# A change to a kernel

A Trainium2 kernel in raw Bass. Each change is traced through the code before it is run; then its result is given, and at the end why.

## The inputs

From the reference program:

~~~python
kernel_name = 'mk_vit_tower_cls_d1_tok_img768_r4_37ea9d'
~~~

The reference program's inputs, by name, type and shape:

~~~text
x: float32 [8, 3, 128, 128]
cls_tok: float32 [1, 1, 192]
L0_tok_patch_w: float32 [192, 3, 16, 16]
L0_tok_patch_b: float32 [192]
L0_tok_ln_g: float32 [192]
L0_tok_ln_b: float32 [192]
L0_tok_qkv_w: float32 [192, 576]
L0_tok_qkv_b: float32 [576]
L0_tok_proj_w: float32 [192, 192]
L0_tok_proj_b: float32 [192]
L0_tok_ff1_w: float32 [192, 768]
L0_tok_ff1_b: float32 [768]
L0_tok_ff2_w: float32 [768, 192]
L0_tok_ff2_b: float32 [192]
L0_attn_qkv_w: float32 [576, 192]
L0_attn_proj_w: float32 [192, 192]
L0_attn_proj_b: float32 [192]
L0_attn_rand_matrix: float32 [12, 16, 32]
L0_ffn_norm1_w: float32 [192]
L0_ffn_norm1_b: float32 [192]
L0_ffn_qkv_w: float32 [576, 192]
L0_ffn_qkv_b: float32 [576]
L0_ffn_proj_w: float32 [192, 192]
L0_ffn_proj_b: float32 [192]
L0_ffn_norm2_w: float32 [192]
L0_ffn_norm2_b: float32 [192]
L0_ffn_w_gate: float32 [192, 8]
L0_ffn_W1: float32 [8, 192, 768]
L0_ffn_b1: float32 [8, 768]
L0_ffn_W2: float32 [8, 768, 192]
L0_ffn_b2: float32 [8, 192]
~~~

## The kernel

This version passes the check below. Parts that the changes do not touch are left out, as marked.

~~~python
from contextlib import ExitStack
import numpy as np
import concourse.bass as bass
from concourse import mybir
F32 = mybir.dt.float32
F32R = mybir.dt.float32r
ALU = mybir.AluOpType
ACT = mybir.ActivationFunctionType
AXX = mybir.AxisListType.X
IMAGES = 8
PATCHES = 64
TOKENS = PATCHES + 1
D = 192
CH = 96
KC = D // CH
HEADS = 12
HD = D // HEADS
# ... lines 18 to 23 stand in the diff
GROUPS = 2
GI = IMAGES // GROUPS
ALL = IMAGES * TOKENS
NG = GI * TOKENS
GATE_ROWS = 104
GATE_TILES = ALL // GATE_ROWS
EPS = 1e-5
DENOM_EPS = 1e-12
# ... lines 32 to 40 stand in the diff
    with ctx:
        def sem(name):
# ... lines 43 to 48 left out
        def place(name, shape, at, dt=F32):
            return nc.alloc_sbuf_tensor_at(name, shape, dt, offset=at)
# ... lines 51 to 57 stand in the diff
        mean_w = own("mean_w", [CH, CH])
        cols96 = own("cols96", [CH, 2 * len(COLS96)])
        cols128 = own("cols128", [128, sum(w for _, w in COLS128)])
        w_gate = own("w_gate", [CH, KC, EXPERTS])
        b2 = own("b2", [EXPERTS, D])
        proj_b_eff = own("proj_b_eff", [CH, 2, KC])
        eps_col = own("eps_col", [CH, 1])
        eps_eps_col = own("eps_eps_col", [CH, 1])
# ... lines 66 to 77 stand in the diff
        nrm = own("nrm", [CH, KC, ALL])
        at_xc = reserve(4 * KC * ALL)
        at_sq = reserve(4 * KC * ALL)
        at_z = reserve(4 * KC * ALL)
        xc = place("xc", [CH, KC, ALL], at_xc)
# ... lines 83 to 88 left out
        ffo = nrm
        x1 = xp
        at_s1 = reserve(4 * (2 * KC * HIDDEN + 2 * FC * D))
        tok_off = [at_s1]
        def tok_place(name, shape):
            t = place(name, shape, tok_off[0])
            tok_off[0] += 4 * int(np.prod(shape[1:]))
# ... lines 96 to 108 stand in the diff
        at_u = reserve(4 * 4 * FC * ALL)
# ... lines 110 to 116 stand in the diff
        eprob = place("eprob", [TOKENS, HEADS, TOKENS], at_u + 3136)
        probT = place("probT", [TOKENS, HEADS, TOKENS], at_u + 6272)
        fq = place("fq", [128, HC, ALL], at_u + 4 * FC * ALL)
        fk = place("fk", [128, HC, ALL], at_u + 4 * FC * ALL + 4 * HC * ALL)
        flin = place("flin", [128, 2, NG], at_u + 4 * FC * ALL + 8 * HC * ALL)
        hg = place("hg", [128, FC, ALL], at_u)
        hh = place("hh", [128, FC, ALL], at_u + 4 * FC * ALL, F32R)
        hl = place("hl", [128, FC, ALL], at_u + 4 * 2 * FC * ALL, F32R)
# ... lines 125 to 131 stand in the diff
        kfeat = own("kfeat", [TOKENS, HC * 128])
        kvbd = own("kvbd", [128, HC, 128])
        w1f = own("w1f", [CH, KC, HIDDEN])
        w2f = own("w2f", [128, FC, D])
        n1, n2 = 4 * KC * HIDDEN, 4 * FC * D
# ... lines 137 to 154 left out
        ps = ctx.enter_context(nc.psum_tensor("ps", [128, 8, 512], F32))
# ... lines 156 to 165 left out
        loaded = {name: sem(f"loaded_{name}") for name, _ in loads}
# ... lines 167 to 176 left out
        ln_log = sem("ln_log")
# ... lines 178 to 186 left out
        ff2_taken = sem("ff2_taken")
        cls_set = sem("cls_set")
        q_ready = sem("q_ready")
        q_taken = sem("q_taken")
        k_ready = sem("k_ready")
        k_taken = sem("k_taken")
        q_copied = sem("q_copied")
        x_copied = sem("x_copied")
        s_ready = sem("s_ready")
        max_ready = sem("max_ready")
        sub_done = sem("sub_done")
        exp_done = sem("exp_done")
        pt_ready = sem("pt_ready")
        pt_taken = sem("pt_taken")
        v_ready = sem("v_ready")
# ... lines 202 to 206 left out
        o_done = sem("o_done")
        pbe_ready = sem("pbe_ready")
        pbe_done = sem("pbe_done")
        proj_ready = sem("proj_ready")
        proj_taken = sem("proj_taken")
        f_ready = sem("f_ready")
        f_lin = sem("f_lin")
        f_done = sem("f_done")
        qf_ready = sem("qf_ready")
        qf_done = sem("qf_done")
        kl_ready = sem("kl_ready")
# ... lines 218 to 221 left out
        perf_vready = sem("perf_vready")
# ... lines 223 to 226 left out
        perf_odone = sem("perf_odone")
# ... lines 228 to 245 left out
        e1_gelu = sem("e1_gelu")
# ... lines 247 to 255 left out
        def cols(g, tokens):
            return slice(g * GI * tokens, (g + 1) * GI * tokens)
        def mean_bank(n, g):
            return 4 * (n % 2) + 2 * g
        def var_bank(n, g):
# ... lines 261 to 269 stand in the diff
                k = slice(2 * i, 2 * i + 2)
                sp.dma_start(patch_w[:, k], dram["patch_w"][:, k]).then_inc(loaded[f"patch_w{i}"], 16)
# ... lines 272 to 299 left out
            for g in range(GROUPS):
                sp.wait_ge(out_ready, g + 1)
                sp.dma_start(out[:, :, cols(g, TOKENS)], outbuf[:, :, cols(g, TOKENS)]).then_inc(stored, 16)
# ... lines 303 to 314 stand in the diff
                one(0)
                rest()
                with pool.Fori(1, IMAGES) as b:
                    one(b)
            def lo1(s, u):
                pool.wait_ge(w1_hi, u + 1)
                nc.gpsimd.tensor_tensor(w1l[s][:], w1f[:], w1h[s][:].bitcast(F32), ALU.subtract).then_inc(w1_lo, 1)
# ... lines 322 to 340 stand in the diff
                nc.gpsimd.tensor_tensor(xl[:, :, c], nrm[:, :, c], xh[:, :, c].bitcast(F32),
                                        ALU.subtract).then_inc(xl_ready, 1)
# ... lines 343 to 352 left out
        def _(act):
# ... lines 354 to 359 left out
            def twice_scale(n, T, g):
                c = cols(g, T)
                act.wait_ge(ln_var, GROUPS * n + g + 1)
                nc.scalar.activation(rstd2[:, c], ps[0:CH, var_bank(n, g), 0:GI * T], ACT.Ln,
                                     scale=1.0 + EPS, bias=eps_eps_col[:, 0:1]).then_inc(twice_log, 1)
                act.wait_ge(twice_log, g + 1)
                nc.scalar.activation(rstd2[:, c], rstd2[:, c], ACT.Exp, scale=-0.5).then_inc(twice_rstd, 1)
            def scale(n, T, g):
                c, v = cols(g, T), GROUPS * n + g + 1
                act.wait_ge(ln_var, v)
                nc.scalar.activation(rstd[:, c], ps[0:CH, var_bank(n, g), 0:GI * T], ACT.Ln,
                                     bias=eps_col[:, 0:1]).then_inc(ln_log, 1)
                act.wait_ge(ln_log, v)
                nc.scalar.activation(rstd[:, c], rstd[:, c], ACT.Exp, scale=-0.5).then_inc(ln_rstd, 1)
            def gelus(f):
                for g in range(GROUPS):
                    for m in range(FC):
                        t = (f * GROUPS + g) * FC + m
                        act.wait_ge(ff1_ready, t + 1)
                        nc.scalar.activation(hid[:, m, cols(g, PATCHES)], ps[:, FF1_0 + t % 4, 0:GI * PATCHES],
# ... lines 380 to 390 stand in the diff
                    act.wait_ge(sub_done, n + 1)
                    act.wait_ge(pt_ready, n)
                    nc.scalar.activation(eprob[0:T, :, 0:T], prob[0:T, :, 0:T], ACT.Exp,
                                         scale=SCALE).then_inc(exp_done, 1)
                def take_v(b):
                    n = IMAGES * a + b
                    act.wait_ge(v_ready, n + 1)
                    nc.scalar.copy(vpad[0:T, :, 0:HD],
                                   ps[0:T, VB, 0:D].rearrange("p (h d) -> p h d", d=HD)).then_inc(v_taken, 1)
                def take_pt(b):
                    n = IMAGES * a + b
                    act.wait_ge(pt_ready, n + 1)
                    half = HEADS // 2
                    for j in range(2):
                        last = nc.scalar.copy(
                            probT[0:T, half * j:half * (j + 1), 0:T],
                            ps[0:T, PT0 + j, 0:half * T].rearrange("p (h t) -> p h t", t=T))
                    last.then_inc(pt_taken, 1)
                def reciprocal(b):
                    n = IMAGES * a + b
                    act.wait_ge(den_ready, n + 1)
                    nc.scalar.activation(lden[:, :, 0:T], den[:, :, 0:T], ACT.Ln).then_inc(den_log, 1)
                    act.wait_ge(den_log, n + 1)
                    nc.scalar.activation(rden[:, :, 0:T], lden[:, :, 0:T], ACT.Exp,
                                         scale=-1.0).then_inc(rden_ready, 1)
                exp(0)
                take_v(0)
                take_pt(0)
                with act.Fori(1, IMAGES) as b:
                    exp(b)
                    reciprocal(b - 1)
                    take_v(b)
                    take_pt(b)
                reciprocal(IMAGES - 1)
# ... lines 425 to 438 left out
                scale(0, PATCHES, g)
# ... lines 440 to 446 stand in the diff
            act.wait_ge(w1_loaded, 16)
            nc.scalar.copy(w1h[0][:], w1f[:]).then_inc(w1_hi, 1)
            def feature_input(t):
                act.wait_ge(f_ready, t + 1)
                if t >= 2:
                    act.wait_ge(f_done, t - 1)
                nc.scalar.activation(flin[:, t % 2, :], ps[:, t % 4, 0:NG], ACT.Identity,
                                     scale=col("feat_mul", 0), bias=col("feat_add", 0)).then_inc(f_lin, 1)
# ... lines 455 to 476 left out
            def key_features(b):
                act.wait_ge(kl_ready, b + 1)
                nc.scalar.activation(kfeat[:], ps[0:TOKENS, KLB, 0:HC * 128], ACT.Exp).then_inc(kf_done, 1)
                act.wait_ge(perf_vready, b + 1)
# ... lines 481 to 487 left out
            take_kv(IMAGES - 1)
# ... lines 489 to 491 left out
            squares(2, TOKENS, 1)
# ... lines 493 to 499 stand in the diff
                scale(3, TOKENS, g)
# ... lines 501 to 512 left out
            def gelu(u, m):
# ... lines 514 to 522 stand in the diff
                        rounded(u - 1, m)
# ... lines 524 to 533 left out
            for m in range(FC):
                if m >= FC - 2:
                    act.wait_ge(hidden_read, EXPERTS // 2 - 1 + m - (FC - 2))
                rounded(EXPERTS - 1, m)
        @block.vector
        def _(dve):
            def centre_tokens(n, T, src, g):
                dve.wait_ge(ln_mean, GROUPS * n + g + 1)
                mean = ps[0:CH, mean_bank(n, g), 0:GI * T].unsqueeze(1).to_broadcast([CH, KC, GI * T])
                c = cols(g, T)
                nc.vector.tensor_tensor(xc[:, :, c], src[:, :, c], mean, ALU.subtract).then_inc(ln_xc, 1)
            def scale_tokens(n, T, g, dst=z, by=rstd, ready=ln_rstd, turn=None):
                dve.wait_ge(ready, GROUPS * n + g + 1 if turn is None else turn)
                dve.wait_ge(ln_xc, GROUPS * n + g + 1)
                c = cols(g, T)
                nc.vector.tensor_tensor(dst[:, :, c], xc[:, :, c], by[:, c].unsqueeze(1).to_broadcast(
                    [CH, KC, GI * T]), ALU.mult).then_inc(ln_z, 1)
            def affine(n, g, w, b, dst, done):
                dve.wait_ge(ln_z, GROUPS * n + g + 1)
                for c in range(KC):
                    last = nc.vector.tensor_scalar(dst[:, c, cols(g, TOKENS)], z[:, c, cols(g, TOKENS)],
                                                   vec(w, c), vec(b, c), ALU.mult, ALU.add)
# ... lines 556 to 584 stand in the diff
                    dve.wait_ge(o_ready, n1)
                    o = ps[:, OB, 0:HC * T].rearrange("p (c t) -> p c t", t=T)
                    nc.vector.stream_shuffle(den[:, :, 0:T], o, shuffle).then_inc(den_ready, 1)
# ... lines 588 to 598 stand in the diff
            def take_proj(p, T, g, m, fn):
                dve.wait_ge(proj_ready, 4 * p + 2 * g + m + 1)
# ... lines 601 to 608 stand in the diff
            nc.vector.memset(eps_eps_col[:], EPS * EPS)
# ... lines 610 to 633 left out
            def take_ff2(f, g, m, fn):
                dve.wait_ge(ff2_ready, 4 * f + 2 * g + m + 1)
                fn(g, m, cols(g, PATCHES), ps[0:CH, 2 * g + m, 0:GI * PATCHES]).then_inc(ff2_taken, 1)
            for g in range(GROUPS):
                for m in range(KC):
# ... lines 639 to 653 stand in the diff
            nc.vector.tensor_copy(h_img[:, :, :, 0],
                                  vec("cls").unsqueeze(2).to_broadcast([CH, KC, IMAGES])).then_inc(cls_set, 1)
            def take_tokens(g, m):
                take_ff2(1, g, m, lambda g, m, c, p: nc.vector.scalar_tensor_tensor(
                    h_img[:, m, GI * g:GI * (g + 1), 1:TOKENS], p.rearrange("p (b t) -> p b t", t=PATCHES),
                    vec("tok_ff2_b", m), x1[:, m, c].rearrange("p (b t) -> p b t", t=PATCHES),
                    ALU.add, ALU.add))
            def feature(t):
# ... lines 662 to 664 left out
                nc.vector.tensor_tensor(dst[:, c % HC, cols(g, TOKENS)], flin[:, t % 2, :],
                                        ps[:, t % 4, 0:NG], ALU.mult).then_inc(f_done, 1)
# ... lines 667 to 678 left out
            def normalise(n):
                dve.wait_ge(consts_set, 4)
                dve.wait_ge(perf_oready, n)
                o = ps[:, POB, 0:HC * TOKENS].rearrange("p (c t) -> p c t", t=TOKENS)
                nc.vector.stream_shuffle(den[:], o, shuffle).then_inc(perf_den, 1)
                dve.wait_ge(perf_den, n)
                nc.vector.tensor_scalar(rden[:], den[:], DENOM_EPS, None, ALU.max).then_inc(clamp_done, 1)
                dve.wait_ge(clamp_done, n)
                nc.vector.reciprocal(lden[:], rden[:]).then_inc(perf_rden, 1)
                dve.wait_ge(perf_rden, n)
                nc.vector.tensor_tensor(oT[:, :, bass.ds((n - 1) * TOKENS, TOKENS)], o, lden[:],
                                        ALU.mult).then_inc(perf_odone, 1)
            def take_perf_proj(g, m):
                take_proj(1, TOKENS, g, m, lambda m, c, p: nc.vector.scalar_tensor_tensor(
                    h[:, m, c], p, vec("perf_proj_b", m), h[:, m, c], ALU.add, ALU.add))
            with dve.Fori(1, IMAGES) as n:
# ... lines 695 to 720 stand in the diff
                affine(3, g, "n2_w", "n2_b", nrm, aff)
                affine(3, g, "n2_w", "n2_b", xh, xh_ready)
                if g == 0:
                    centre_tokens(3, TOKENS, xp, 1)
            nc.vector.tensor_tensor(h[:], h[:], xp[:], ALU.add).then_inc(base_ready, 1)
            steps = [0]
            def step(ins):
                steps[0] += 1
                ins.then_inc(gchain, 1)
                dve.wait_ge(gchain, steps[0])
# ... lines 731 to 756 left out
            nc.vector.tensor_copy(gates_T[:, n:ALL], ps[0:EE, 6, 0:GATE_ROWS]).then_inc(gt_taken, 1)
            for g in range(GROUPS):
                dve.wait_ge(g0_ready, g + 1)
                nc.vector.tensor_copy(gate_b[0][:, cols(g, TOKENS)], ps[:, 4 + 3 * g, 0:NG]).then_inc(g0_taken, 1)
            def gate(t, m, s):
                dve.wait_ge(e1_gelu, t + 1)
                nc.vector.tensor_tensor(gh[m % 2][:], hg[:, m, :], gate_b[s][:], ALU.mult).then_inc(gated, 1)
            def iteration(u, s, turn, last=False):
                for m in range(FC):
# ... lines 766 to 770 left out
                    elif not last:
                        dve.wait_ge(g_loaded[1 - s], 16 * (turn + 1))
# ... lines 773 to 791 left out
        def _(pe):
            def product(dst, pairs):
                for i, (lhsT, rhs) in enumerate(pairs):
                    last = nc.tensor.matmul(dst, lhsT, rhs, start=i == 0, stop=i == len(pairs) - 1)
                return last
            def means(n, T, src, g):
                product(ps[0:CH, mean_bank(n, g), 0:GI * T],
                        [(mean_w[:], src[:, k, cols(g, T)]) for k in range(KC)]).then_inc(ln_mean, 1)
            def variances(n, T, g):
# ... lines 801 to 813 stand in the diff
                variances(n, T, 1)
            def feed_forward(f, src, wait_src):
# ... lines 816 to 824 left out
            def ff2_tile(f, g, m):
                pe.wait_ge(ff1_gelu, (f * GROUPS + g + 1) * FC)
                product(ps[0:CH, 2 * g + m, 0:GI * PATCHES],
                        [(ff2_w[:, k, m * CH:(m + 1) * CH], hid[:, k, cols(g, PATCHES)])
# ... lines 829 to 846 stand in the diff
                pe.wait_ge(x_copied, IMAGES * k + b + 1)
                if not (isinstance(b, int) and before + b == 0):
# ... lines 849 to 864 stand in the diff
                    if not (isinstance(n, int) and n == 0):
                        pe.wait_ge(v_taken, n)
                    product(ps[0:T, VB, 0:D],
                            [(x_img[:, c, 0:T], wv[blk][:, c, :]) for c in range(KC)]).then_inc(v_ready, 1)
                def transposes(n):
                    have("ident")
                    pe.wait_ge(exp_done, n + 1)
# ... lines 872 to 878 left out
                def output_free(n1):
                    if not (isinstance(n1, int) and n1 == 1):
                        pe.wait_ge(o_done, n1 - 1)
                def weigh(n1):
# ... lines 883 to 885 left out
                    for i in range(HEADS):
                        c, j = divmod(i, HPC)
# ... lines 888 to 910 stand in the diff
                output_free(first + IMAGES)
                weigh(first + IMAGES)
            def project(p, blk, T, g, m):
                product(ps[0:CH, proj_bank(p, g, m), 0:GI * T],
                        [(wo[blk][:, c, m * CH:(m + 1) * CH], oT[:, c, cols(g, T)])
                         for c in range(HC)]).then_inc(proj_ready, 1)
# ... lines 917 to 939 left out
            for g in range(GROUPS):
                for m in range(KC):
                    ff2_tile(0, g, m)
# ... lines 943 to 951 stand in the diff
            feed_forward(1, x1, lambda g: pe.wait_ge(proj_taken, 2 * (g + 1)))
            ff2_tile(1, 0, 0)
            ff2_tile(1, 0, 1)
            have("perf_wq", "perf_wk", "rand_w", "perf_wv", "perf_wo")
            def feature_product(t):
                g, c = divmod(t, 2 * HC)
                if t >= 4:
                    pe.wait_ge(f_done, t - 3)
                w = wq["perf"] if c < HC else wk["perf"]
                o = (c % HC) * 128
                product(ps[:, t % 4, 0:NG], [(w[:, k, o:o + 128], nrm[:, k, cols(g, TOKENS)])
                                             for k in range(KC)]).then_inc(f_ready, 1)
            def first_features():
                pe.wait_ge(ln_z, GROUPS + 1)
# ... lines 966 to 972 stand in the diff
                feature_product(t)
            for g in range(GROUPS):
                pe.wait_ge(f_done, 2 * HC * g + HC)
                for c in range(HC):
# ... lines 977 to 979 left out
                    product(ps[:, 4 + t % 2, 0:NG],
                            [(rand_w[:, c, :], fq[:, c, cols(g, TOKENS)])]).then_inc(qf_ready, 1)
            def key_logits(b):
                pe.wait_ge(q_copied, IMAGES + b + 1)
# ... lines 984 to 987 left out
                last.then_inc(kl_ready, 1)
# ... lines 989 to 997 left out
            def perf_out(b):
                pe.wait_ge(kv_taken, b + 1)
                if not (isinstance(b, int) and b == 0):
                    pe.wait_ge(perf_odone, b)
# ... lines 1002 to 1005 left out
            pe.wait_ge(f_done, 2 * GROUPS * HC)
# ... lines 1007 to 1018 left out
            pe.wait_ge(perf_odone, GI)
            project(1, "perf", TOKENS, 0, 0)
            project(1, "perf", TOKENS, 0, 1)
            perf_out(IMAGES - 1)
            have("ffn_wq", "ffn_wk", "ffn_wv", "ffn_wo", "w_gate", "b2")
# ... lines 1024 to 1039 stand in the diff
                                   [(nrm[:, k, t * GATE_ROWS:(t + 1) * GATE_ROWS], w_gate[:, k, :])
                                    for k in range(KC)])
                return last
# ... lines 1043 to 1050 stand in the diff
                pe.wait_ge(gchain, 13)
                for t in range(GATE_TILES):
                    bank, o = (5, t * GATE_ROWS) if t < 4 else (6, 0)
                    last = nc.tensor.transpose(ps[0:EXPERTS, bank, o:o + GATE_ROWS], gates[:, t, :],
# ... lines 1055 to 1067 left out
            def first_layer(u, s, m):
                t = FC * u + m
                if not (isinstance(t, int) and t < 2):
                    pe.wait_ge(e1_gelu, t - 1)
# ... lines 1072 to 1119 left out
            second_layer(EXPERTS - 2, 0, FC - 1).then_inc(hidden_read, 1)
            pe.wait_ge(w2_lo, EXPERTS)
            for m in range(FC):
                second_layer(EXPERTS - 1, 1, m, last_expert=True)
def positions():
# ... lines 1125 to 1127 left out
    table = np.zeros((PATCHES, D), np.float32)
    table[:, 0::2] = np.sin(angle)
    table[:, 1::2] = np.cos(angle)
    return table
# ... lines 1132 to 1143 stand in the diff
        return rows(out.reshape(HEADS * PAD, D), 128)
    def pad_vec(v):
        out = np.zeros((HEADS, PAD), np.float32)
        out[:, :HD] = v.reshape(HEADS, HD)
        return out.reshape(HC, 128).T
    o = {}
    x = a["x"].reshape(IMAGES, 3, 8, 16, 8, 16)
    o["patches"] = rows(x.transpose(1, 3, 5, 0, 2, 4).reshape(HIDDEN, IMAGES * PATCHES), 128)
    o["patch_w"] = rows(a["L0_tok_patch_w"].reshape(D, HIDDEN).T, 128)
    o["ff1_w"] = rows(a["L0_tok_ff1_w"], CH)
    o["ff2_w"] = rows(a["L0_tok_ff2_w"], 128)
# ... lines 1155 to 1162 stand in the diff
    for i in range(HEADS):
        c, j = divmod(i, HPC)
        r[c, j, :HD, j] = a["L0_attn_rand_matrix"][i]
        r[c, j, HD:, j] = 1.0
# ... lines 1167 to 1169 left out
    o["w1"] = a["L0_ffn_W1"].reshape(EXPERTS, KC, CH, HIDDEN).transpose(0, 2, 1, 3)
    o["w2"] = a["L0_ffn_W2"].reshape(EXPERTS, FC, 128, D).transpose(0, 2, 1, 3)
    v96 = {"patch_b": a["L0_tok_patch_b"], "tok_ln_g": a["L0_tok_ln_g"], "tok_ln_b": a["L0_tok_ln_b"],
           "tok_ff2_b": a["L0_tok_ff2_b"], "tok_proj_b": a["L0_tok_proj_b"],
# ... lines 1174 to 1179 stand in the diff
            "b1": a["L0_ffn_b1"].reshape(EXPERTS * FC, 128).T,
# ... lines 1181 to 1192 stand in the diff
    o["mean_w"] = np.full((CH, CH), 1.0 / D, np.float32)
    return {k: np.ascontiguousarray(v, dtype=np.float32) for k, v in o.items()}
# ... lines 1195 to 1206 left out
~~~

## The check

Each version is built for the chip and then run in the instruction-level simulator with its race detector on. The run must end, and the outputs must be finite and agree with the reference within bounds. A version can fail by a data race, a semaphore race, a deadlock, NaN or inf, wrong values, a read of memory that it has not written, or a refusal by the build. The simulator fills memory that was never written with NaN and refuses most reads of bytes that still belong to an earlier tile.

## Change 1, to the kernel above

~~~diff
--- before.py
+++ after.py
@@ -18,6 +18,7 @@
 PAD = 32
 HPC = 128 // PAD
 HC = HEADS // HPC
+HQ = HEADS // KC
 HIDDEN = 768
 FC = HIDDEN // 128
 EXPERTS = 8
@@ -32,9 +33,8 @@
 FEATURES = 2 * HD
 SCALE = float(HD) ** -0.5
 COLS96 = ["patch_b", "tok_ln_g", "tok_ln_b", "tok_ff2_b", "tok_proj_b", "perf_proj_b",
-          "n1_w", "n1_b", "ffn_proj_b", "n2_w", "n2_b", "cls"]
-COLS128 = [("tok_ff1_b", FC), ("tok_q_b", HC), ("tok_k_b", HC), ("tok_v_b", HC),
-           ("ffn_q_b", HC), ("ffn_k_b", HC), ("ffn_v_b", HC), ("b1", EXPERTS * FC),
+          "n1_w", "n1_b", "ffn_proj_b", "n2_w", "n2_b", "cls", "tok_q_b", "tok_k_b", "ffn_q_b", "ffn_k_b"]
+COLS128 = [("tok_ff1_b", FC), ("tok_v_b", HC), ("ffn_v_b", HC), ("b1", EXPERTS * FC),
            ("feat_add", 1), ("feat_mul", 1)]
 def build_tower(nc, dram, out):
     ctx = ExitStack()
@@ -51,7 +51,7 @@
         def own(name, shape, dt=F32):
             return place(name, shape, reserve(4 * int(np.prod(shape[1:]))), dt)
         ident = own("ident", [128, 128])
-        headmask = own("headmask", [128, HPC])
+        headmask = own("headmask", [CH, HQ])
         earlier = own("earlier", [128, EXPERTS, EXPERTS])
         pos = own("pos", [CH, KC, PATCHES])
         pos_b = own("pos_b", [CH, KC, PATCHES])
@@ -66,12 +66,11 @@
         def vec(name, c=None):
             i = 2 * COLS96.index(name)
             return cols96[:, i:i + KC] if c is None else cols96[:, i + c:i + c + 1]
+        def place128(name):
+            return sum(w for _, w in COLS128[:[n for n, _ in COLS128].index(name)])
         def col(name, j):
-            i = 0
-            for n, w in COLS128:
-                if n == name:
-                    return cols128[:, i + j:i + j + 1]
-                i += w
+            i = place128(name) + j
+            return cols128[:, i:i + 1]
         h = own("h", [CH, KC, ALL])
         x2 = own("x2", [CH, KC, ALL])
         xp = own("xp", [CH, KC, ALL])
@@ -96,13 +95,14 @@
             return t
         ff1_w = tok_place("ff1_w", [CH, KC, HIDDEN])
         ff2_w = tok_place("ff2_w", [128, FC, D])
-        wq = {"tok": tok_place("tok_wq", [CH, KC, HC * 128])}
-        wk = {"tok": tok_place("tok_wk", [CH, KC, HC * 128])}
+        wq = {"tok": tok_place("tok_wq", [CH, KC, D])}
+        wk = {"tok": tok_place("tok_wk", [CH, KC, D])}
         wv = {"tok": tok_place("tok_wv", [CH, KC, D])}
         wo = {"tok": tok_place("tok_wo", [128, HC, D])}
         for blk in ("perf", "ffn"):
-            wq[blk] = own(f"{blk}_wq", [CH, KC, HC * 128])
-            wk[blk] = own(f"{blk}_wk", [CH, KC, HC * 128])
+            width = HC * 128 if blk == "perf" else D
+            wq[blk] = own(f"{blk}_wq", [CH, KC, width])
+            wk[blk] = own(f"{blk}_wk", [CH, KC, width])
             wv[blk] = own(f"{blk}_wv", [CH, KC, D])
             wo[blk] = own(f"{blk}_wo", [128, HC, D])
         rand_w = own("rand_w", [128, HC, 128])
@@ -110,7 +110,8 @@
         patches = place("patches", [128, FC, IMAGES * PATCHES], at_u + 4 * FC * ALL)
         patch_w = place("patch_w", [128, FC, D], at_u + 4 * 2 * FC * ALL)
         hid = place("hid", [128, FC, IMAGES * PATCHES], at_u)
-        kbd = place("kbd", [128, HC, HPC, ALL], at_u + 4 * FC * ALL)
+        kbd = place("kbd", [CH, KC, HQ, ALL], at_u + 4 * FC * ALL)
+        qS = place("qS", [CH, KC, ALL], at_u + 4 * 3 * FC * ALL)
         qT = place("qT", [128, HC, ALL], at_u + 4 * 3 * FC * ALL)
         oT = place("oT", [128, HC, ALL], at_u + 4 * 3 * FC * ALL + 4 * HC * ALL)
         prob = place("prob", [TOKENS, HEADS, TOKENS], at_u)
@@ -125,7 +126,7 @@
         q_img = own("q_img", [128, HC, TOKENS])
         x_img = own("x_img", [CH, KC, TOKENS])
         vpad = own("vpad", [TOKENS, HEADS, PAD])
-        rowmax = own("rowmax", [TOKENS, HEADS])
+        rowmax = own("rowmax", [TOKENS, 2, HEADS])
         den = own("den", [128, HC, TOKENS])
         rden = own("rden", [128, HC, TOKENS])
         lden = own("lden", [128, HC, TOKENS])
@@ -261,9 +262,8 @@
             return 4 * (n % 2) + 2 * g + 1
         def proj_bank(p, g, m):
             return 4 * (p % 2) + 2 * g + m
-        PATCH0, FF1_0, Q0, K0, PT0, VB, OB = 4, 4, 4, 6, 3, 5, 6
+        PATCH0, FF1_0, Q0, K0, PT0, VB, OB = 4, 4, 4, 6, 4, 6, 7
         KLB, PVB, KVB, POB = 0, 1, 2, 3
-        BIASB, BIASC = 3, 510
         @block.sync
         def _(sp):
             for i in range(PS):
@@ -303,12 +303,12 @@
             sp.wait_ge(stored, 16 * GROUPS)
         @block.gpsimd
         def _(pool):
-            def copies(T, q_src, x_src, q_read, x_read, before, rest):
+            def copies(T, q_dst, q_src, x_src, q_read, x_read, before, rest):
                 def one(b):
                     n = before + b
                     if not (isinstance(n, int) and n == 0):
                         pool.wait_ge(q_read, n)
-                    nc.gpsimd.tensor_copy(q_img[:, :, 0:T], q_src[:, :, bass.ds(b * T, T)]).then_inc(q_copied, 1)
+                    nc.gpsimd.tensor_copy(q_dst[:, :, 0:T], q_src[:, :, bass.ds(b * T, T)]).then_inc(q_copied, 1)
                     if not (isinstance(n, int) and n == 0):
                         pool.wait_ge(x_read, n)
                     nc.gpsimd.tensor_copy(x_img[:, :, 0:T], x_src[:, :, bass.ds(b * T, T)]).then_inc(x_copied, 1)
@@ -322,19 +322,21 @@
             def lo2(s, u):
                 pool.wait_ge(w2_hi, u + 1)
                 nc.gpsimd.tensor_tensor(w2l[s][:], w2f[:], w2h[s][:].bitcast(F32), ALU.subtract).then_inc(w2_lo, 1)
-            pool.wait_ge(q_taken, HC)
-            copies(PATCHES, qT, ffo, s_ready, v_ready, 0, lambda: pool.wait_ge(q_taken, GROUPS * HC))
+            q_half = q_img[0:CH, 0:KC, :]
+            pool.wait_ge(q_taken, KC)
+            copies(PATCHES, q_half, qS, ffo, s_ready, v_ready, 0, lambda: pool.wait_ge(q_taken, GROUPS * KC))
             lo1(0, 0)
             pool.wait_ge(f_done, 2 * HC)
-            copies(TOKENS, fk, nrm, kl_ready, perf_vready, 0, lambda: pool.wait_ge(f_done, 2 * GROUPS * HC))
+            copies(TOKENS, q_img[:], fk, nrm, kl_ready, perf_vready, 0, lambda: pool.wait_ge(f_done, 2 * GROUPS * HC))
             for g in range(GROUPS):
                 c = cols(g, TOKENS)
                 pool.wait_ge(ln_rstd, 2 * GROUPS + g + 1)
                 nc.gpsimd.tensor_tensor(x2[:, :, c], xc[:, :, c],
                                         rstd[:, c].unsqueeze(1).to_broadcast([CH, KC, NG]),
                                         ALU.mult).then_inc(x2_ready, 1)
-            pool.wait_ge(q_taken, GROUPS * HC + HC)
-            copies(TOKENS, qT, nrm, s_ready, v_ready, IMAGES, lambda: pool.wait_ge(q_taken, 2 * GROUPS * HC))
+            pool.wait_ge(q_taken, GROUPS * KC + KC)
+            copies(TOKENS, q_half, qS, nrm, s_ready, v_ready, IMAGES,
+                   lambda: pool.wait_ge(q_taken, 2 * GROUPS * KC))
             for g in range(GROUPS):
                 c = cols(g, TOKENS)
                 pool.wait_ge(xh_ready, g + 1)
@@ -380,11 +382,11 @@
                                              ACT.Gelu_apprx_tanh, bias=col("tok_ff1_b", m)).then_inc(ff1_gelu, 1)
             def take_q(a, T, bias, tiles):
                 for i in tiles:
-                    g, c = divmod(i, HC)
-                    t = a * GROUPS * HC + i
+                    g, c = divmod(i, KC)
+                    t = a * GROUPS * KC + i
                     act.wait_ge(q_ready, t + 1)
-                    nc.scalar.activation(qT[:, c, cols(g, T)], ps[:, Q0 + t % 2, 0:GI * T], ACT.Identity,
-                                         bias=col(bias, c)).then_inc(q_taken, 1)
+                    nc.scalar.activation(qS[:, c, cols(g, T)], ps[0:CH, Q0 + t % 2, 0:GI * T], ACT.Identity,
+                                         bias=vec(bias, c)).then_inc(q_taken, 1)
             def attention(a, T):
                 def exp(b):
                     n = IMAGES * a + b
@@ -440,7 +442,7 @@
             act.wait_ge(loaded["cols128"], 16)
             gelus(0)
             exp_and_log()
-            take_q(0, PATCHES, "tok_q_b", range(GROUPS * HC))
+            take_q(0, PATCHES, "tok_q_b", range(GROUPS * KC))
             attention(0, PATCHES)
             gelus(1)
             exp_and_log()
@@ -493,7 +495,7 @@
             take_q(1, TOKENS, "ffn_q_b", [0])
             twice_scale(2, TOKENS, 1)
             scale(2, TOKENS, 1)
-            take_q(1, TOKENS, "ffn_q_b", range(1, GROUPS * HC))
+            take_q(1, TOKENS, "ffn_q_b", range(1, GROUPS * KC))
             attention(1, TOKENS)
             for g in range(GROUPS):
                 squares(3, TOKENS, g)
@@ -514,9 +516,8 @@
                 t = FC * u + m
                 act.wait_ge(e1_ready, t + 1)
                 p = 2 * (m % 2)
-                first = sum(w for _, w in COLS128[:7])
                 nc.scalar.activation(hg[:, m, :].rearrange("p (g t) -> p g t", g=GROUPS), ps[:, p:p + 2, 0:NG],
-                                     ACT.Gelu, bias=cols128[:, bass.ds(first + t, 1)]).then_inc(e1_gelu, 1)
+                                     ACT.Gelu, bias=cols128[:, bass.ds(place128("b1") + t, 1)]).then_inc(e1_gelu, 1)
             def iteration(u, s, first=False, last=False):
                 for m in range(FC):
                     if not first:
@@ -556,29 +557,30 @@
                 last.then_inc(done, 1)
             def take_k(a, T, bias, tiles):
                 for i in tiles:
-                    g, c = divmod(i, HC)
-                    t = a * GROUPS * HC + i
+                    g, c = divmod(i, KC)
+                    t = a * GROUPS * KC + i
                     dve.wait_ge(k_ready, t + 1)
                     nc.vector.scalar_tensor_tensor(
                         kbd[:, c, :, cols(g, T)],
-                        ps[:, K0 + t % 2, 0:GI * T].unsqueeze(1).to_broadcast([128, HPC, GI * T]),
-                        col(bias, c),
-                        headmask[:].unsqueeze(2).to_broadcast([128, HPC, GI * T]),
+                        ps[0:CH, K0 + t % 2, 0:GI * T].unsqueeze(1).to_broadcast([CH, HQ, GI * T]),
+                        vec(bias, c),
+                        headmask[:].unsqueeze(2).to_broadcast([CH, HQ, GI * T]),
                         ALU.add, ALU.mult).then_inc(k_taken, 1)
             shuffle = [HD + i % HD for i in range(PAD)]
-            def attention(a, T, between):
+            def attention(a, T, bias, between):
                 first = IMAGES * a
-                def centre(n):
+                def centre(n, half):
                     dve.wait_ge(s_ready, n + 1)
-                    sc = ps[0:T, 0:HC, 0:HPC * T].rearrange("p c (h t) -> p c h t", t=T)
-                    nc.vector.tensor_reduce(rowmax[0:T, :].rearrange("p (c h) -> p c h", c=HC), sc,
+                    sc = ps[0:T, 2 * half:2 * half + KC, 0:HQ * T].rearrange("p c (h t) -> p c h t", t=T)
+                    nc.vector.tensor_reduce(rowmax[0:T, half].rearrange("p (c h) -> p c h", c=KC), sc,
                                             AXX, ALU.max).then_inc(max_ready, 1)
                     dve.wait_ge(max_ready, n + 1)
-                    dve.wait_ge(exp_done, n)
-                    m = rowmax[0:T, :].rearrange("p (c h) -> p c h", c=HC).unsqueeze(3).to_broadcast(
-                        [T, HC, HPC, T])
+                    if not (isinstance(n, int) and n == 0):
+                        dve.wait_ge(exp_done, n)
+                    m = rowmax[0:T, half].rearrange("p (c h) -> p c h", c=KC).unsqueeze(3).to_broadcast(
+                        [T, KC, HQ, T])
                     nc.vector.tensor_tensor(
-                        prob[0:T, :, 0:T].rearrange("p (c h) t -> p c h t", c=HC), sc, m,
+                        prob[0:T, :, 0:T].rearrange("p (c h) t -> p c h t", c=KC), sc, m,
                         ALU.subtract).then_inc(sub_done, 1)
                 def normalise(n1):
                     dve.wait_ge(consts_set, 4)
@@ -588,11 +590,14 @@
                     dve.wait_ge(rden_ready, n1)
                     nc.vector.tensor_tensor(oT[:, :, bass.ds((n1 - first - 1) * T, T)], o, rden[:, :, 0:T],
                                             ALU.mult).then_inc(o_done, 1)
-                centre(first)
-                centre(first + 1)
-                with dve.Fori(first + 1, first + IMAGES - 1) as n:
-                    centre(n + 1)
+                centre(first, 0)
+                bias()
+                centre(first + 1, 1)
+                with dve.Fori(first + 1, first + IMAGES - 1, 2) as n:
+                    centre(n + 1, 0)
                     normalise(n)
+                    centre(n + 2, 1)
+                    normalise(n + 1)
                 normalise(first + IMAGES - 1)
                 between()
                 normalise(first + IMAGES)
@@ -601,8 +606,7 @@
                 fn(m, cols(g, T), ps[0:CH, proj_bank(p, g, m), 0:GI * T]).then_inc(proj_taken, 1)
             def proj_bias(i, name):
                 dve.wait_ge(pbe_ready, i + 1)
-                nc.vector.tensor_tensor(proj_b_eff[:, i, :], ps[0:CH, BIASB, BIASC:BIASC + KC],
-                                        vec(name),
+                nc.vector.tensor_tensor(proj_b_eff[:, i, :], ps[0:CH, OB, 0:KC], vec(name),
                                         ALU.add).then_inc(pbe_done, 1)
                 dve.wait_ge(pbe_done, i + 1)
             nc.vector.memset(vpad[:], 1.0).then_inc(consts_set, 1)
@@ -639,15 +643,14 @@
                     take_ff2(0, g, m, lambda g, m, c, p: nc.vector.tensor_scalar(
                         ffo[:, m, c], p, vec("tok_ff2_b", m), None, ALU.add))
             dve.wait_ge(loaded["headmask"], 16)
-            take_k(0, PATCHES, "tok_k_b", range(GROUPS * HC))
-            proj_bias(0, "tok_proj_b")
+            take_k(0, PATCHES, "tok_k_b", range(GROUPS * KC))
             def take_tok_proj(g, m):
                 take_proj(0, PATCHES, g, m, lambda m, c, p: nc.vector.scalar_tensor_tensor(
                     x1[:, m, c], p, proj_b_eff[:, 0, m:m + 1], id0[:, m, c], ALU.add, ALU.add))
             def first_half(take):
                 take(0, 0)
                 take(0, 1)
-            attention(0, PATCHES, lambda: first_half(take_tok_proj))
+            attention(0, PATCHES, lambda: proj_bias(0, "tok_proj_b"), lambda: first_half(take_tok_proj))
             take_tok_proj(1, 0)
             take_tok_proj(1, 1)
             h_img = h[:].rearrange("p k (b t) -> p k b t", t=TOKENS)
@@ -695,26 +698,25 @@
                 normalise(n)
             first_half(take_perf_proj)
             normalise(IMAGES)
-            take_perf_proj(1, 0)
             def scale_twice(g):
                 scale_tokens(2, TOKENS, g, z, rstd2, twice_rstd, g + 1)
                 affine(2, g, "n1_w", "n1_b", nrm, aff)
             centre_tokens(2, TOKENS, h, 0)
+            take_perf_proj(1, 0)
             take_perf_proj(1, 1)
             scale_twice(0)
             centre_tokens(2, TOKENS, h, 1)
             take_k(1, TOKENS, "ffn_k_b", [0])
             scale_twice(1)
-            take_k(1, TOKENS, "ffn_k_b", range(1, GROUPS * HC))
-            proj_bias(1, "ffn_proj_b")
+            take_k(1, TOKENS, "ffn_k_b", range(1, GROUPS * KC))
             def take_ffn_proj(g, m):
                 if g == m == 0:
                     dve.wait_ge(x2_ready, GROUPS)
                 take_proj(2, TOKENS, g, m, lambda m, c, p: nc.vector.scalar_tensor_tensor(
                     xp[:, m, c], p, proj_b_eff[:, 1, m:m + 1], x2[:, m, c], ALU.add, ALU.add))
-            attention(1, TOKENS, lambda: first_half(take_ffn_proj))
+            attention(1, TOKENS, lambda: proj_bias(1, "ffn_proj_b"), lambda: first_half(take_ffn_proj))
+            centre_tokens(3, TOKENS, xp, 0)
             take_ffn_proj(1, 0)
-            centre_tokens(3, TOKENS, xp, 0)
             take_ffn_proj(1, 1)
             for g in range(GROUPS):
                 scale_tokens(3, TOKENS, g)
@@ -801,13 +803,21 @@
                 pe.wait_ge(ln_sq, GROUPS * n + g + 1)
                 product(ps[0:CH, var_bank(n, g), 0:GI * T],
                         [(mean_w[:], sq[:, k, cols(g, T)]) for k in range(KC)]).then_inc(ln_var, 1)
-            def then_layernorm(n, T, src, tile, taken, turn, filler=None):
-                tile(1, 0)
-                pe.wait_ge(taken, turn[0])
-                means(n, T, src, 0)
-                tile(1, 1)
-                variances(n, T, 0)
-                pe.wait_ge(taken, turn[1])
+            def then_layernorm(n, T, src, tile, taken, turns, early=False, filler=None):
+                def first_means():
+                    pe.wait_ge(taken, turns[0])
+                    means(n, T, src, 0)
+                if early:
+                    first_means()
+                    tile(1, 0)
+                    variances(n, T, 0)
+                    tile(1, 1)
+                else:
+                    tile(1, 0)
+                    first_means()
+                    tile(1, 1)
+                    variances(n, T, 0)
+                pe.wait_ge(taken, turns[1])
                 means(n, T, src, 1)
                 if filler:
                     filler()
@@ -829,18 +839,18 @@
                          for k in range(FC)]).then_inc(ff2_ready, 1)
             def queries_keys(a, blk, T, src, tiles):
                 for i in tiles:
-                    g, c = divmod(i, HC)
-                    t = a * GROUPS * HC + i
-                    if t % (GROUPS * HC) >= 2:
+                    g, c = divmod(i, KC)
+                    t = a * GROUPS * KC + i
+                    if i >= 2:
                         pe.wait_ge(q_taken, t - 1)
                         pe.wait_ge(k_taken, t - 1)
                     for w, bank, done in ((wq, Q0 + t % 2, q_ready), (wk, K0 + t % 2, k_ready)):
-                        product(ps[:, bank, 0:GI * T],
-                                [(w[blk][:, k, c * 128:(c + 1) * 128], src[:, k, cols(g, T)])
+                        product(ps[0:CH, bank, 0:GI * T],
+                                [(w[blk][:, k, c * CH:(c + 1) * CH], src[:, k, cols(g, T)])
                                  for k in range(KC)]).then_inc(done, 1)
             def value_bias(blk, name):
                 for m in range(KC):
-                    last = product(ps[0:CH, BIASB, BIASC + m:BIASC + m + 1],
+                    last = product(ps[0:CH, OB, m:m + 1],
                                    [(wo[blk][:, c, m * CH:(m + 1) * CH], col(name, c)) for c in range(HC)])
                 last.then_inc(pbe_ready, 1)
             def values(b, k, T, blk, bank, taken, before, done):
@@ -849,16 +859,17 @@
                     pe.wait_ge(taken, before + b)
                 product(ps[0:T, bank, 0:D],
                         [(x_img[:, c, 0:T], wv[blk][:, c, :]) for c in range(KC)]).then_inc(done, 1)
-            def attention(a, k, T, blk):
+            def attention(a, k, T, blk, bias_name):
                 first = IMAGES * a
-                def scores(n):
+                def scores(n, half):
                     pe.wait_ge(q_copied, n + IMAGES * (k - a) + 1)
-                    if not (isinstance(n, int) and n == 0):
-                        pe.wait_ge(sub_done, n)
-                    for c in range(HC):
+                    if not (isinstance(n, int) and n < first + 2):
+                        pe.wait_ge(sub_done, n - 1)
+                    for c in range(KC):
                         last = nc.tensor.matmul(
-                            ps[0:T, c, 0:HPC * T].rearrange("p (h t) -> p h t", t=T),
-                            q_img[:, c, 0:T], kbd[:, c, :, bass.ds((n - first) * T, T)], start=True, stop=True)
+                            ps[0:T, 2 * half + c, 0:HQ * T].rearrange("p (h t) -> p h t", t=T),
+                            q_img[0:CH, c, 0:T], kbd[:, c, :, bass.ds((n - first) * T, T)],
+                            start=True, stop=True)
                     last.then_inc(s_ready, 1)
                 def vals(n):
                     pe.wait_ge(x_copied, n + IMAGES * (k - a) + 1)
@@ -888,23 +899,27 @@
                         last = nc.tensor.matmul(ps[PAD * j:PAD * (j + 1), OB, c * T:(c + 1) * T],
                                                 vpad[0:T, i, :], probT[0:T, i, 0:T], start=True, stop=True)
                     last.then_inc(o_ready, 1)
-                def step(n, last=False):
+                def step(n, half, last=False):
                     if not last:
-                        scores(n + 1)
+                        scores(n + 1, half)
                     output_free(n)
                     vals(n)
                     weigh(n)
                     transposes(n)
-                pe.wait_ge(k_taken, GROUPS * HC * a + HC)
-                scores(first)
-                pe.wait_ge(k_taken, GROUPS * HC * (a + 1))
-                scores(first + 1)
+                pe.wait_ge(k_taken, KC * (GROUPS * a + 1))
+                scores(first, 0)
+                pe.wait_ge(k_taken, KC * GROUPS * (a + 1))
+                value_bias(blk, bias_name)
+                scores(first + 1, 1)
                 vals(first)
                 transposes(first)
-                step(first + 1)
-                with pe.Fori(first + 2, first + IMAGES - 1) as n:
-                    step(n)
-                step(first + IMAGES - 1, last=True)
+                pe.wait_ge(pbe_done, a + 1)
+                step(first + 1, 0)
+                with pe.Fori(first + 2, first + IMAGES - 2, 2) as n:
+                    step(n, 1)
+                    step(n + 1, 0)
+                step(first + IMAGES - 2, 1)
+                step(first + IMAGES - 1, 0, last=True)
                 pe.wait_ge(o_done, first + GI)
                 project(k, blk, T, 0, 0)
                 project(k, blk, T, 0, 1)
@@ -943,9 +958,8 @@
             have("tok_wq", "tok_wk", "tok_wv", "tok_wo", "ident", "cols128")
             for g in range(GROUPS):
                 pe.wait_ge(ff2_taken, 2 * (g + 1))
-                queries_keys(0, "tok", PATCHES, ffo, range(HC * g, HC * (g + 1)))
-            value_bias("tok", "tok_v_b")
-            attention(0, 0, PATCHES, "tok")
+                queries_keys(0, "tok", PATCHES, ffo, range(KC * g, KC * (g + 1)))
+            attention(0, 0, PATCHES, "tok", "tok_v_b")
             pe.wait_ge(o_done, IMAGES)
             project(0, "tok", PATCHES, 1, 0)
             project(0, "tok", PATCHES, 1, 1)
@@ -966,7 +980,8 @@
                 feature_product(0)
                 feature_product(1)
             pe.wait_ge(cls_set, 1)
-            then_layernorm(1, TOKENS, h, lambda g, m: ff2_tile(1, g, m), ff2_taken, (6, 8), first_features)
+            then_layernorm(1, TOKENS, h, lambda g, m: ff2_tile(1, g, m), ff2_taken, (6, 8),
+                           filler=first_features)
             for t in range(2, 2 * GROUPS * HC):
                 if t == 2 * HC:
                     pe.wait_ge(ln_z, 2 * GROUPS)
@@ -1024,16 +1039,15 @@
             def first_queries_keys():
                 pe.wait_ge(aff, 1)
                 queries_keys(1, "ffn", TOKENS, nrm, [0])
-            pe.wait_ge(perf_odone, IMAGES)
-            then_layernorm(2, TOKENS, h, lambda g, m: project(1, "perf", TOKENS, g, m), proj_taken,
-                           (6, 8), first_queries_keys)
-            queries_keys(1, "ffn", TOKENS, nrm, range(1, HC))
+            def last_perf_proj(g, m):
+                pe.wait_ge(perf_odone, IMAGES)
+                project(1, "perf", TOKENS, g, m)
+            then_layernorm(2, TOKENS, h, last_perf_proj, proj_taken, (6, 8), early=True,
+                           filler=first_queries_keys)
+            queries_keys(1, "ffn", TOKENS, nrm, range(1, KC))
             pe.wait_ge(aff, GROUPS)
-            queries_keys(1, "ffn", TOKENS, nrm, range(HC, GROUPS * HC))
-            pe.wait_ge(ln_log, 3 * GROUPS)
-            value_bias("ffn", "ffn_v_b")
-            attention(1, 2, TOKENS, "ffn")
-            pe.wait_ge(o_done, 2 * IMAGES)
+            queries_keys(1, "ffn", TOKENS, nrm, range(KC, GROUPS * KC))
+            attention(1, 2, TOKENS, "ffn", "ffn_v_b")
             def logits(tiles):
                 for t in tiles:
                     last = product(ps[0:GATE_ROWS, 4, t * EXPERTS:(t + 1) * EXPERTS],
@@ -1043,8 +1057,11 @@
             def first_logits():
                 pe.wait_ge(aff, GROUPS + 1)
                 logits(range(NG // GATE_ROWS))
-            then_layernorm(3, TOKENS, xp, lambda g, m: project(2, "ffn", TOKENS, g, m), proj_taken,
-                           (10, 12), first_logits)
+            def last_ffn_proj(g, m):
+                pe.wait_ge(o_done, 2 * IMAGES)
+                project(2, "ffn", TOKENS, g, m)
+            then_layernorm(3, TOKENS, xp, last_ffn_proj, proj_taken, (10, 12), early=True,
+                           filler=first_logits)
             pe.wait_ge(aff, 2 * GROUPS)
             logits(range(NG // GATE_ROWS, GATE_TILES)).then_inc(gl_ready, 1)
             def gates_by_expert():
@@ -1132,12 +1149,9 @@
 def layout(a):
     def rows(w, part):
         return w.reshape(-1, part, w.shape[-1]).transpose(1, 0, 2)
-    def pad_cols(w, twice=False):
-        out = np.zeros((D, HEADS, PAD), np.float32)
-        out[:, :, :HD] = w.reshape(D, HEADS, HD)
-        if twice:
-            out[:, :, HD:] = w.reshape(D, HEADS, HD)
-        return rows(out.reshape(D, HEADS * PAD), CH)
+    def twice(w):
+        w = w.reshape(D, HEADS, HD)
+        return rows(np.concatenate([w, w], axis=2).reshape(D, HEADS * PAD), CH)
     def pad_rows(w):
         out = np.zeros((HEADS, PAD, D), np.float32)
         out[:, :HD] = w.reshape(HEADS, HD, D)
@@ -1155,8 +1169,9 @@
     for blk, w, p in (("tok", a["L0_tok_qkv_w"], a["L0_tok_proj_w"]),
                       ("perf", a["L0_attn_qkv_w"].T, a["L0_attn_proj_w"].T),
                       ("ffn", a["L0_ffn_qkv_w"].T, a["L0_ffn_proj_w"].T)):
-        o[f"{blk}_wq"] = pad_cols(w[:, 0:D], blk == "perf")
-        o[f"{blk}_wk"] = pad_cols(w[:, D:2 * D], blk == "perf")
+        cut = twice if blk == "perf" else (lambda m: rows(m, CH))
+        o[f"{blk}_wq"] = cut(w[:, 0:D])
+        o[f"{blk}_wk"] = cut(w[:, D:2 * D])
         o[f"{blk}_wv"] = rows(w[:, 2 * D:3 * D], CH)
         o[f"{blk}_wo"] = pad_rows(p)
     r = np.zeros((HC, HPC, PAD, HPC, FEATURES), np.float32)
@@ -1174,6 +1189,8 @@
            "perf_proj_b": a["L0_attn_proj_b"], "n1_w": a["L0_ffn_norm1_w"], "n1_b": a["L0_ffn_norm1_b"],
            "ffn_proj_b": a["L0_ffn_proj_b"], "n2_w": a["L0_ffn_norm2_w"], "n2_b": a["L0_ffn_norm2_b"],
            "cls": a["cls_tok"]}
+    for blk, bias in (("tok", a["L0_tok_qkv_b"]), ("ffn", a["L0_ffn_qkv_b"])):
+        v96[f"{blk}_q_b"], v96[f"{blk}_k_b"] = bias[0:D], bias[D:2 * D]
     o["cols96"] = np.concatenate([v96[n].reshape(KC, CH).T for n in COLS96], axis=1)
     upper = (np.arange(128) % PAD >= HD)[:, None]
     v128 = {"tok_ff1_b": a["L0_tok_ff1_b"].reshape(FC, 128).T,
@@ -1181,12 +1198,11 @@
             "feat_add": np.where(upper, 0.0, SCALE ** 0.5).astype(np.float32),
             "feat_mul": np.where(upper, -0.5 * SCALE, 0.0).astype(np.float32)}
     for blk, bias in (("tok", a["L0_tok_qkv_b"]), ("ffn", a["L0_ffn_qkv_b"])):
-        for i, n in enumerate("qkv"):
-            v128[f"{blk}_{n}_b"] = pad_vec(bias[i * D:(i + 1) * D])
+        v128[f"{blk}_v_b"] = pad_vec(bias[2 * D:])
     o["cols128"] = np.concatenate([v128[n] for n, _ in COLS128], axis=1)
-    head = np.arange(128) // PAD
+    head = np.arange(CH) // HD
     o["ident"] = np.eye(128, dtype=np.float32)
-    o["headmask"] = (head[:, None] == np.arange(HPC)[None, :]).astype(np.float32)
+    o["headmask"] = (head[:, None] == np.arange(HQ)[None, :]).astype(np.float32)
     e = np.arange(EXPERTS)
     o["earlier"] = np.broadcast_to((e[None, :] < e[:, None]).astype(np.float32), (128, EXPERTS, EXPERTS))
     o["pos"] = rows(positions().T, CH)
~~~

### Trace

1. Hunks in order.
   - Constants: `HQ = 6`; q/k biases move from `COLS128` to `COLS96`.
   - `headmask` becomes [96, 6]; `place128` replaces the loop in `col`.
   - tok/ffn `wq`, `wk` shrink to width 192; `kbd` becomes [96, 2, 6, 520]; `qS` is new; `rowmax` gets two halves.
   - Banks: `PT0` 4, `VB` 6, `OB` 7; `BIASB` goes.
   - Pool: `copies` takes `q_dst`; `q_taken` counts use `KC`.
   - ACT: `take_q` writes `qS`; `b1` offset.
   - DVE: `take_k`, `centre(n, half)`, a loop with step 2, `proj_bias` inside attention; order around layernorms 2 and 3.
   - PE: `then_layernorm(early)`, `queries_keys`, `value_bias` in `OB`, `scores(n, half)`, unrolled steps; the `ln_log` wait goes.
   - Host layout: `twice`, unpadded rows, v96/v128, `headmask`.

2. Does the new head layout give the same scores? Column `c*96+p` is head `6c + p//16`. `head = np.arange(CH) // HD` masks row p to column p//16, so `kbd[:, c, hh]` holds only head 6c+hh. The matmul contracts 96 rows and yields 6·65 = 390 fp32 columns, within the 512 of a bank, which the Trainium skill gives as the limit. `prob ... "p (c h) t"` with c=2, h=6 is again head order. Biases use `reshape(KC, CH).T` and `vec(bias, c)`, the same split.

3. Space and offsets in `at_u`. `kbd` is 4·2·6·520 = 24960 bytes from 12480, ending at 37440, as the old shape did. `qS` takes 4160 bytes from 37440, before `oT` at 43680. `prob`, `eprob`, `probT` end below 12480. The remaining growth is tens of bytes against several KiB of weights removed.

4. Who orders ACT's new read of `cols96` after its load? `take_q(0)` waits `q_ready`; PE issued that after `pe.wait_ge(ff2_taken, 2 * (g + 1))`, which DVE raised on instructions that already read `vec("tok_ff2_b", m)`. The load is ordered by DVE's own earlier wait, itself in left-out lines, as those earlier uses need. `place128("b1")` is 6+3+3 = 12, matching the new list.

5. Loop counts, first=0. DVE: `centre(0,0)`, `centre(1,1)`, then n=1,3,5 gives centres 2..7 with halves 0,1,0,1,0,1 and normalises 1..6; 7 and 8 follow. PE: scores 0 and 1, `step(1,0)` does scores 2 half 0; n=2,4 gives scores 3,4,5,6; `step(6,1)` does scores 7 half 1; `step(7)` is last. The parities match on both engines.

6. Do score banks get overwritten while read? Half 0 is banks 0-1, half 1 banks 2-3. `scores(n)` waits `sub_done` n-1, meaning subtraction n-2, the last reader of that half. For n=2 that is 1; for n=7 it is 6. `rowmax` half is rewritten only after `s_ready` n+1, which follows that same subtraction. `prob` is single, and `dve.wait_ge(exp_done, n)` keeps exp n-1 ahead.

7. Can the deeper lookahead deadlock? Trip n=2 on PE: scores 3 needs `q_copied` 4. Pool copy b=3 needs `s_ready` 3, raised in step 1, and the preceding x copy b=2 needs `v_ready` 2, also raised in step 1. `output_free(2)` needs `o_done` 1; DVE does normalise 1 after centre 2, which needs exp 1, which needs transposes 0. Those were issued before step 1. Normalise 2 follows centre 3, needing exp 2, available after transposes 1. Last trip: `output_free(7)` needs normalise 6, behind centre 7, whose scores were issued in step 6. No cycle.

8. The bias in bank 7. `value_bias` follows `k_taken` 4 (or 8), so no K reader remains in banks 6-7. Its two column groups are finished one after the other. DVE reads it in `proj_bias` between centres first and first+1; PE waits `pbe_done` before the first `weigh` into `OB`. Centre(first) needs scores first, already issued, so the order closes.

9. Transposes write banks 4-5, the old Q banks. They wait `exp_done`, and ACT runs every `take_q` before its first exp; the Trainium skill describes ScalarE's queue as strict FIFO. Bank 6 for values follows all `take_k`.

10. The removed `pe.wait_ge(ln_log, 3 * GROUPS)`: may scores 8 and 9 overwrite variance banks 1 and 3 while ACT reads them? Scores 8 waits `q_copied` 17. Pool's copy behind it waits `q_taken` 4+2 = 6. ACT's fifth take is tile 0; the sixth comes after `scale(2, TOKENS, 1)`, which itself waits `ln_log` after its Ln. Banks 1 and 3 are therefore read out. Mean banks 0 and 2 are read by DVE before `k_taken` 6, which PE waits for. The exemption `n < first + 2` is thus covered.

11. Early means, layernorm 2. PE writes bank 0 after `proj_taken` 6, before `perf_odone` 8. Bank 0's reader is ACT's `key_features(7)`; `perf_out(7)`, earlier on PE, waits `kv_taken` 8, raised by ACT's later `take_kv(7)`. Bank 3 is written only after the `perf_odone` wait in `last_perf_proj`. DVE now does centre(2,0) before `take_perf_proj(1, 0)`, matching PE's means before tile(1,0); variances need squares, which need that centre. Tile 1,1 and `taken` 8 follow. Layernorm 2 neither blocks nor collides on the printed lines.

12. Early means, layernorm 3. Bank 4 was a transpose bank; `weigh(16)`, earlier on PE, consumes `probT`, so it must wait for `take_pt(7)`; that wait is in left-out lines, and they are untouched. Projections use banks 0-3 after transposes 15 waited `exp_done` 16, hence after every subtraction. Bank 7 is written after the `o_done` 16 wait in `last_ffn_proj`. `centre_tokens(3, ..., 0)` follows `x2_ready`, so Pool is done with `xc`.

13. `queries_keys` reuse: a=1, i=2 is t=6, waiting for 5 takes, that is tile t=4 in the same banks. Tiles i=0,1 enter banks 4-7 after `proj_taken` 8. `take_k(1, [0])` overwrites `fq`/`fk`, whose readers precede normalise 8 on DVE.

14. The riskiest access is scores 8 into banks 0-1 with the `ln_log` wait gone; `pool.wait_ge(q_taken, GROUPS * KC + KC)` closes it. Left-out waits and the step argument of `Fori` remain the only uncertainty. The forecast is a pass.

Verdict before the run: it passes the check (chance of passing: 85 in 100).

### Result

The version passed the check.

## Why change 1 passed

A near version failed with a data race:

~~~text
RaceCondition: Single-core race (core 0)
WRITE(rowmax_105) without proper synchronization with prior op READ(rowmax_105) which is DVE instruction #28, but this WRITE is only synchronized with DVE instructions through #27.
Prior Instruction I-938 : DVE TensorTensor wait:S[exp_done]>=1 out=[dt.float32@prob_93_set:[[780, 64], [65, 12], [1, 64]]] in=[dt.float32@ps_set+1024:[[4096, 64], [512, 2], [1, 384]], dt.float32@rowmax_105_set:[[12, 64], [1, 12], [0, 64]]] op=AluOpType.subtract  update:S[sub_done]++1
[cut]
~~~

From that version to this one:

~~~diff
--- before.py
+++ after.py
@@ -127,5 +127,5 @@
         x_img = own("x_img", [CH, KC, TOKENS])
         vpad = own("vpad", [TOKENS, HEADS, PAD])
-        rowmax = own("rowmax", [TOKENS, HEADS])
+        rowmax = own("rowmax", [TOKENS, 2, HEADS])
         den = own("den", [128, HC, TOKENS])
         rden = own("rden", [128, HC, TOKENS])
@@ -573,10 +573,10 @@
                     dve.wait_ge(s_ready, n + 1)
                     sc = ps[0:T, 2 * half:2 * half + KC, 0:HQ * T].rearrange("p c (h t) -> p c h t", t=T)
-                    nc.vector.tensor_reduce(rowmax[0:T, :].rearrange("p (c h) -> p c h", c=KC), sc,
+                    nc.vector.tensor_reduce(rowmax[0:T, half].rearrange("p (c h) -> p c h", c=KC), sc,
                                             AXX, ALU.max).then_inc(max_ready, 1)
                     dve.wait_ge(max_ready, n + 1)
                     if not (isinstance(n, int) and n == 0):
                         dve.wait_ge(exp_done, n)
-                    m = rowmax[0:T, :].rearrange("p (c h) -> p c h", c=KC).unsqueeze(3).to_broadcast(
+                    m = rowmax[0:T, half].rearrange("p (c h) -> p c h", c=KC).unsqueeze(3).to_broadcast(
                         [T, KC, HQ, T])
                     nc.vector.tensor_tensor(
~~~

The place that broke in the near version is `rowmax`. In the kernel before the change, `scores(n)` waited `sub_done` n, so `s_ready` n+1 proved subtraction n-1 finished, and one `rowmax` was safe. The change loosens this to `pe.wait_ge(sub_done, n - 1)`: `s_ready` n+1 now proves only subtraction n-2.

The passing version declares `rowmax = own("rowmax", [TOKENS, 2, HEADS])` and uses `rowmax[0:T, half]`. The reduce of centre n overwrites the half last read by subtraction n-2, which is just what `s_ready` n+1 covers.

The near version kept one `rowmax`. Its message prints the earlier reader: a subtract with `exp_done`>=1 and `ps_set+1024`, banks 2 and 3, so `centre(first + 1, 1)`, n=1. The writer is cut; likely it is the reduce of centre 2, next on DVE, whose `s_ready` 3 needs only `sub_done` 1, the subtraction of centre 0. "synchronized with DVE instructions through #27" then fits the `max_ready` wait, likely #27 being centre 1's reduce.

The rule is in the message: a DVE write needs a proven order after an earlier DVE read; queue order is not counted. `prob` stays single because `dve.wait_ge(exp_done, n)` covers it. Whether the near version harms a chip is not run.

The trace in hindsight. The forecast was right. Step 6 decided it: `scores(n)` proves subtraction n-2, and "`rowmax` half is rewritten only after `s_ready` n+1" is enough only because `rowmax` has two halves, which the near version lacked. Step 14 ranked scores 8 as riskiest, while the near run that is shown broke at `rowmax`. Step 9 leaned on FIFO order; the printed `q_copied` wait behind `rest()` and `q_taken` 4 also closes it. Steps 4, 11 and 12 rested on left-out lines: the `cols96` load wait, `take_kv`, and the wait in `weigh`. The simulator pass settles these, and the step argument of `Fori`, for the check only.

To carry over. When a wait that orders a double-buffered producer is loosened by one trip, recheck every single buffer whose reuse that wait also protected, including buffers written and read by one engine, and match each to a half or another wait.
